# A change to a kernel

A Trainium2 kernel in raw Bass. Each change is traced through the code before it is run; then its result is given, and at the end why.

## The inputs

The reference program's inputs, by name, type and shape:

~~~text
L0_attn_x: float32 [8, 512, 128]
L0_attn_alpha: float32 []
L0_attn_Wq: float32 [128, 128]
L0_attn_bq: float32 [128]
L0_attn_Wk: float32 [128, 128]
L0_attn_bk: float32 [128]
L0_attn_Wv: float32 [128, 128]
L0_attn_bv: float32 [128]
L0_attn_W_o: float32 [16, 8, 8]
L0_attn_Wfc: float32 [128, 128]
L0_attn_bfc: float32 [128]
L0_ffn_router_w: float32 [8, 128]
L0_ffn_expert_bias: float32 [8]
L0_ffn_w1: float32 [8, 256, 128]
L0_ffn_w3: float32 [8, 256, 128]
L0_ffn_w2: float32 [8, 128, 256]
L0_ffn_sw1: float32 [2, 256, 128]
L0_ffn_sw3: float32 [2, 256, 128]
L0_ffn_sw2: float32 [2, 128, 256]
L1_attn_Wq: float32 [128, 128]
L1_attn_Wk: float32 [128, 128]
L1_attn_Wv: float32 [128, 128]
L1_attn_Wo: float32 [128, 128]
L1_ffn_w_g: float32 [8, 128]
L1_ffn_c_fc: float32 [8, 128, 512]
L1_ffn_c_proj: float32 [8, 512, 128]
~~~

## The kernel

This version passes the check below. Parts that the changes do not touch are left out, as marked.

~~~python
from contextlib import ExitStack
import concourse.bass as bass
from concourse import mybir
ALU = mybir.AluOpType
ACT = mybir.ActivationFunctionType
AX = mybir.AxisListType
F32 = mybir.dt.float32
F32R = mybir.dt.float32r
BF16 = mybir.dt.bfloat16
I32 = mybir.dt.int32
P = 128
B, S, D = 8, 512, 128
TOK = B * S
TPC = S // P
TILES = TOK // P
H, HD = 16, 8
E = 8
# ... lines 18 to 20 left out
U0, U1 = NSH + E, E
CAP = int(1.25 * TOK * 2 / E)
EPS = 1e-5
NEG = -1e30
WIN = 2 * P
HALO = 64
# ... lines 27 to 29 left out
def macaron(nc, x, alpha, w_qkv0, bias_rows0, wo0, wo0_t, wfc0, router0, expert_bias, up0, down0,
            w_qkv1, wo1, router1, up1, down1, out, stop_after=99):
    ctx = ExitStack()
    with ctx:
        def sb(name, shape, dt=F32, stack=ctx):
            return stack.enter_context(nc.sbuf_tensor(name, shape, dt))
        def sem(name):
            return ctx.enter_context(nc.semaphore(name))
        ps = ctx.enter_context(nc.psum_tensor("ps", [P, 8, 512], F32))
        X = sb("X", [P, TILES, D])
        XT = sb("XT", [P, TOK])
        up1_hi = sb("up1_hi", [P, U1, HID1], F32R)
        up1_lo = sb("up1_lo", [P, U1, HID1], F32R)
        dn1 = sb("dn1", [P, U1, HB1, D])
        ident = sb("ident", [P, P])
        ident_b = sb("ident_b", [P, P], BF16)
        before = sb("before", [P, P], BF16)
        ones_b = sb("ones_b", [P, P], BF16)
# ... lines 48 to 54 stand in the diff
        bn = sb("bn", [P, TPC, 6])
        mv = sb("mv", [P, TPC, 2])
        var_eps = sb("var_eps", [P, TPC])
        rstd = sb("rstd", [P, TPC])
        xn = sb("xn", [P, TPC, D])
        xT_c = sb("xT_c", [P, S])
        alpha_s = sb("alpha_s", [P, 1])
        col = sb("col", [P, 24])
        load = {k: sem(f"load_{k}") for k in ("x", "up0", "up1", "rest", "small")}
        staged_free = sem("staged_free")
        consts_ready = sem("consts_ready")
        bar = sem("phase_barrier")
        stored = sem("stored")
        step = sem("route_step")
        names = ["P", "F0a", "A0", "F0b", "F1a", "A1", "F1b"]
        sems = {}
# ... lines 71 to 77 stand in the diff
                          "oT_tr", "oT_ready", "o_done", "x_added", "dg_done", "dp_ready", "u_ready", "y_ready",
                          "s_ready", "t_ready", "pvh_done", "y_exp"]
            sems[n] = {k: sem(f"{n}_{k}") for k in kinds if not (k == "x" or (n == "A0" and k in (
                "dg_done", "dp_ready", "u_ready", "y_ready", "s_ready", "t_ready", "pvh_done", "y_exp")) or (n == "A1" and k in (
                    "sc_done", "sc_free", "m_ready", "q2_tr", "q2_copied", "st_done", "p_ready", "pv_done")))}
        ENGINES = 4
# ... lines 84 to 90 stand in the diff
            eng.drain()
            for t in range(TPC):
# ... lines 93 to 133 stand in the diff
            eng.sem_inc(s["tr_done"], 1)
        def norm_credits_scalar(eng, s):
            eng.sem_inc(s["xt_copied"], 2)
# ... lines 137 to 155 stand in the diff
                            j = e * HB + hb
                            eng.wait_ge(free, c * (U * HB) + j + 1)
# ... lines 158 to 169 stand in the diff
                        eng.wait_ge(s["acc_done"], c * U + d + 1)
                        for t in range(TPC):
                            for hb in range(HB):
                                last = eng.matmul(ps[:, 4 + d % 2, t * P:(t + 1) * P],
# ... lines 174 to 181 stand in the diff
            if lay == 1:
                eng.sem_inc(s["act_done"], RING)
            eng.preload_act_table(ACT.Silu)
            with eng.Fori(0, B) as c:
                for j in range(U * HB):
                    n = c * (U * HB) + j
                    eng.wait_ge(s["up_done"], n + 1)
# ... lines 189 to 196 stand in the diff
                norm_credits_vector(eng, s, nxt)
            eng.sem_inc(s["h_ready"], RING)
            eng.sem_inc(s["acc_done"], 2)
            more = RING if lay == 1 else 0
            with eng.Fori(0, B) as c:
                eng.drain()
                eng.tensor_copy(cw_c[:, :, :], cw[:, bass.ds(TPC * c, TPC), :])
                for e in range(U + 1):
                    if e < U:
                        eng.wait_ge(s["dn_done"], c * U + e + 1)
                        for hb in range(HB):
                            j = e * HB + hb
                            eng.wait_ge(s["act_done"], c * (U * HB) + j + 1 + more)
                            a = act_out[:, j % RING, :]
                            b = ps[:, (j * G + 1) % 4, :] if lay == 0 else a
                            eng.tensor_tensor(hT[:, e % 2, hb, :], a, b, ALU.mult).then_inc(s["h_ready"], 1)
                    if e > 0:
                        d = e - 1
                        eng.drain()
                        eng.wait_ge(s["dn_done"], c * U + d + 3)
                        for t in range(TPC):
                            x_t = X[:, bass.ds(TPC * c + t, 1), :].rearrange("p a d -> p (a d)")
                            routed = d - (U - E)
                            last = eng.scalar_tensor_tensor(
                                out=x_t if d == U - 1 else acc[:, t, :],
                                in0=ps[:, 4 + d % 2, t * P:(t + 1) * P],
# ... lines 223 to 234 stand in the diff
                return a.unsqueeze(2).to_broadcast([P, TILES, E])
            src = logits
            for k in range(2):
                eng.tensor_reduce(m[:, k, :], src[:, :, :], AX.X, ALU.max)
                eng.drain()
                eng.tensor_tensor(work[:, 0], src[:, :, :], be(m[:, k, :]), ALU.is_equal)
                eng.drain()
                eng.tensor_tensor(work[:, 1], work[:, 0], incr[:, :].unsqueeze(1).to_broadcast([P, TILES, E]), ALU.mult)
                eng.drain()
                eng.tensor_reduce(m[:, 2, :], work[:, 1], AX.X, ALU.max)
# ... lines 245 to 247 left out
                if k == 0:
                    eng.scalar_tensor_tensor(out=work[:, 2].rearrange("p t e -> p (t e)"),
                                             in0=oh[:, 0].rearrange("p t e -> p (t e)"), scalar=NEG,
                                             in1=logits[:, :, :].rearrange("p t e -> p (t e)"),
                                             op0=ALU.mult, op1=ALU.add)
                    eng.drain()
                    src = work[:, 2]
            eng.tensor_tensor(ex[:, 0, :], m[:, 1, :], m[:, 0, :], ALU.subtract).then_inc(step, 1)
# ... lines 256 to 259 left out
            eng.tensor_scalar(ex[:, 2, :], ex[:, 1, :], 1.0, None, ALU.add)
# ... lines 261 to 265 left out
            if lay == 1:
                eng.wait_ge(step, n + 4)
                w3 = ps[:, 0, :].rearrange("p (k e t) -> p k e t", k=2, e=E)
                t3 = ps[:, 1, :].rearrange("p (k e t) -> p k e t", k=2, e=E)
# ... lines 270 to 272 left out
                for e in range(E):
                    eng.tensor_tensor_scan(cum[:, e, :], ones_f[:, 0:2 * TILES], tot[:, e].rearrange("p k t -> p (k t)"),
                                           0.0, ALU.mult, ALU.add)
                eng.drain()
                eng.tensor_tensor(cum[:, :, :], cum[:, :, :], tot[:, :, :, :].rearrange("p e k t -> p e (k t)"),
                                  ALU.subtract)
                eng.drain()
                for k in range(2):
                    eng.tensor_tensor(rank[:, k], cum[:, :, k * TILES:(k + 1) * TILES].rearrange("p e t -> p t e"),
                                      w3[:, k].rearrange("p e t -> p t e"), ALU.add)
# ... lines 283 to 291 left out
            eng.tensor_tensor(work[:, 2], work[:, 0], work[:, 1], ALU.add)
# ... lines 293 to 306 left out
        def route_buffers(stack, phase):
            def b(name, shape, dt=F32):
                return sb(f"{phase}_{name}", shape, dt, stack)
            return [b("r_work", [P, 3, TILES, E]), b("r_oh", [P, 2, TILES, E]), b("r_ohb", [P, 2, E, TILES], BF16),
                    b("r_m", [P, 3, TILES]), b("r_ex", [P, 3, TILES]), b("r_pr", [P, 2, TILES]),
                    b("r_rank", [P, 2, TILES, E]), b("r_tot", [P, E, 2, TILES]), b("r_cum", [P, E, 2 * TILES]), incr]
        out_w1 = sb("out_w1", [P, D])
        qkv_w1_s = sb("qkv_w1_s", [P, 3 * D])
        incr = sb("incr", [P, E])
# ... lines 316 to 318 left out
        def project_tensor(eng, s, c, lay):
            eng.wait_ge(s["xs_ready"], c + 1)
            for t in range(TPC):
                if t >= 2:
                    eng.wait_ge(s["asm_done"], c * TPC + t - 1)
                eng.matmul(ps[:, 6 + t % 2, 0:3 * D], xT_c[:, t * P:(t + 1) * P], qkv_w[lay][:, :],
# ... lines 325 to 329 left out
        def tail_tensor(eng, s, c, lay, OT, on, oT):
            for t in range(TPC):
# ... lines 332 to 334 left out
                for g in range(4):
                    last = eng.transpose(ps[:, 4, g * P:(g + 1) * P], OT[:, g, t * P:(t + 1) * P], ident[:, :])
                last.then_inc(s["on_tr"], 1)
# ... lines 338 to 342 left out
        def tail_vector(eng, s, c, lay, on, rden):
            for t in range(TPC):
# ... lines 345 to 348 left out
                eng.tensor_tensor(on[:, :].rearrange("p (h d) -> p h d", d=HD), v[:, :, 0:HD],
                                  rden[:, :].unsqueeze(2).to_broadcast([P, H, HD]), ALU.mult).then_inc(s["on_ready"], 1)
                eng.wait_ge(s["o_done"], c * TPC + t + 1)
                x_t = X[:, bass.ds(TPC * c + t, 1), :].rearrange("p a d -> p (a d)")
                if lay == 0:
                    eng.tensor_tensor(x_t, x_t, bfc[:, :], ALU.add)
                    eng.drain()
                eng.tensor_tensor(x_t, x_t, ps[:, 5, P:2 * P], ALU.add).then_inc(s["x_added"], 1)
# ... lines 357 to 365 left out
        with ExitStack() as st:
            stage = sb("stage", [P, U0 * 2 * HID0], F32, st)
            stage1 = sb("stage1", [P, U1 * HID1], F32, st)
            wo_bd = sb("wo_bd", [P, P], F32, st)
            iota_i = sb("iota_i", [P, E], I32, st)
            def body(block):
                s = sems["P"]
                @block.sync
                def _(eng):
                    eng.dma_start(X[:, :, :], x).then_inc(load["x"], 16)
# ... lines 376 to 382 stand in the diff
                    eng.wait_ge(consts_ready, 1)
                    for h in range(H):
                        eng.dma_start(wo_t[h * HD:(h + 1) * HD, h * HD:(h + 1) * HD], wo0_t[h]).then_inc(load["small"], 16)
                    eng.dma_start(stage[:, :], up0).then_inc(load["up0"], 16)
                    eng.dma_start(dn0[:, :, :, :], down0).then_inc(load["rest"], 16)
                    eng.dma_start(stage1[:, :], up1).then_inc(load["up1"], 16)
                    eng.dma_start(dn1[:, :, :, :], down1).then_inc(load["rest"], 16)
                @block.gpsimd
                def _(eng):
                    eng.memset(wo_t[:, :], 0.0)
                    eng.drain().then_inc(consts_ready, 1)
                    eng.memset(ident[:, :], 0.0)
# ... lines 395 to 400 stand in the diff
                                      pattern=[[-1, P]], channel_multiplier=1)
                    eng.affine_select(out=before[:, :], in_=ones_b[:, :], compare_op=ALU.is_gt, fill=0.0, base=0,
                                      pattern=[[1, P]], channel_multiplier=-1)
                    eng.drain()
                    eng.tensor_copy(ident_b[:, :], ident[:, :])
                    eng.tensor_copy(incr[:, :], iota_i[:, :])
                    eng.drain().then_inc(consts_ready, 1)
                    with eng.Fori(0, B) as c:
                        norm_gpsimd(eng, s, c)
                    eng.wait_ge(load["up1"], 16)
                    eng.tensor_copy(up1_hi[:, :, :].rearrange("p u n -> p (u n)"), stage1[:, :])
                    eng.drain()
                    eng.tensor_tensor(up1_lo[:, :, :].rearrange("p u n -> p (u n)"), stage1[:, :],
                                      up1_hi[:, :, :].rearrange("p u n -> p (u n)").bitcast(F32), ALU.subtract)
                    barrier(eng, 0)
                @block.tensor
                def _(eng):
                    norm_credits_tensor(eng, s)
                    eng.wait_ge(consts_ready, 2)
                    eng.wait_ge(load["small"], 16 * (12 + H))
                    with eng.Fori(0, B) as c:
                        norm_tensor(eng, s, c, 0)
                    eng.matmul(ps[:, 0, 0:D], wo_t[:, :], wfc[:, :], start=True, stop=True).then_inc(step, 1)
                    barrier(eng, 0)
                @block.scalar
# ... lines 426 to 432 stand in the diff
                @block.vector
                def _(eng):
                    norm_credits_vector(eng, s, 0)
# ... lines 436 to 442 stand in the diff
                    eng.drain()
                    eng.tensor_tensor(up0_lo[:, :, :].rearrange("p u n -> p (u n)"), stage[:, :],
                                      up0_hi[:, :, :].rearrange("p u n -> p (u n)").bitcast(F32), ALU.subtract)
                    eng.wait_ge(load["rest"], 32)
                    barrier(eng, 0)
            run("P", body)
        state = {"step": 1, "bar": 1}
        def ffn_phase(name, lay, nxt):
            s = sems[name]
            n0, b0 = state["step"], state["bar"]
            state["step"] += ROUTE_STEPS[lay]
            state["bar"] += 1
# ... lines 455 to 462 stand in the diff
                with ExitStack() as st2:
                    buf = route_buffers(st2, name)
                    route_done = sem(f"{name}_route_done")
                    def body_r(block):
# ... lines 467 to 473 stand in the diff
                        def _(eng):
                            route_scalar(eng, buf, n0)
                            eng.drain().then_inc(route_done, 1)
                            eng.wait_ge(route_done, 3)
                        @block.tensor
                        def _(eng):
                            route_tensor(eng, buf, n0, lay)
                            eng.drain().then_inc(route_done, 1)
                            eng.wait_ge(route_done, 3)
                    run(name, body_r)
# ... lines 484 to 490 stand in the diff
                        ffn_scalar(eng, s, lay, act_out, nxt)
                        barrier(eng, b0)
                    @block.vector
                    def _(eng):
                        ffn_vector(eng, s, lay, act_out, hT, acc, nxt)
# ... lines 496 to 502 stand in the diff
            lo, hi = max(0, t * P - HALO), min(S, t * P - HALO + WIN)
            return lo, hi, lo - (t * P - HALO), hi - (t * P - HALO)
        def unit_head(u, r, b):
            return 2 * (u // 2) + r, 2 * (u % 2) + b
        def attn0():
            name, lay, nxt = "A0", 0, 0
            s = sems[name]
            b0, n0 = state["bar"], state["step"]
            state["bar"] += 1
            state["step"] += 5
            with ExitStack() as st:
                def ab(n, shape, dt=F32):
                    return sb(f"{name}_{n}", shape, dt, st)
                xa = ab("xa", [P, S])
                QA = ab("QA", [P, TPC, H, 32], F32R)
                KA = ab("KA", [P, TPC, H, 32], F32R)
                VA = ab("VA", [P, TPC, H, 32])
                QT = ab("QT", [P, 4, S], F32R)
                KT = ab("KT", [P, 4, S], F32R)
                PT = ab("PT", [P, 2, 2, 2, WIN])
                OT = ab("OT", [P, 4, S])
# ... lines 524 to 532 left out
                def body(block):
                    @block.gpsimd
                    def _(eng):
# ... lines 536 to 542 left out
                        with eng.Fori(0, B) as c:
                            norm_gpsimd(eng, s, c)
                        barrier(eng, b0)
                    @block.scalar
                    def _(eng):
# ... lines 548 to 552 left out
                        eng.sem_inc(s["p_ready"], 2)
                        with eng.Fori(0, B) as c:
                            eng.activation(xa[:, :], XT[:, bass.ds(c * S, S)], ACT.Copy).then_inc(s["xs_ready"], 1)
                            for t in range(TPC):
                                eng.wait_ge(s["qk_tr"], c * TPC + t + 1)
                                for bank, dst in ((4, QT), (5, KT)):
                                    eng.activation(dst[:, :, t * P:(t + 1) * P],
                                                   ps[:, bank, :].rearrange("p (g q) -> p g q", g=4),
# ... lines 561 to 563 left out
                                eng.activation(QT[:, :, t * P:(t + 1) * P],
                                               ps[:, 4, :].rearrange("p (g q) -> p g q", g=4),
                                               ACT.Copy).then_inc(s["q2_copied"], 1)
                            for n in range(4 * TPC):
                                _, _, w0, w1 = window(n % TPC)
                                b = 2 * (n % 2)
                                eng.wait_ge(s["st_done"], c * 16 + n + 1)
                                eng.wait_ge(s["pv_done"], c * 16 + n + 1)
                                eng.activation(PT[:, n % 2, :, :, w0:w1],
# ... lines 573 to 579 stand in the diff
                        norm_credits_vector(eng, s, nxt)
                        eng.sem_inc(s["sc_free"], 2)
                        ends = XT[:, :].rearrange("p (b s) -> p b s", b=B)
                        eng.wait_ge(step, n0 + 1)
                        eng.tensor_tensor(col[:, 0:B], ends[:, :, S - 1], ends[:, :, S - 2], ALU.subtract)
                        eng.tensor_scalar(col[:, 18:19], col[:, 17:18], 1.0, None, ALU.add)
                        eng.drain()
                        eng.scalar_tensor_tensor(out=col[:, 8:16], in0=col[:, 0:B], scalar=-1.0, in1=col[:, 0:B],
                                                 op0=ALU.mult, op1=ALU.max)
                        eng.reciprocal(col[:, 19:20], col[:, 18:19])
                        eng.drain()
                        eng.tensor_reduce(col[:, 16:17], col[:, 8:16], AX.X, ALU.add)
                        eng.tensor_scalar(col[:, 20:21], col[:, 19:20], -1.0, 1.0, ALU.mult, ALU.add)
                        eng.drain()
                        eng.tensor_tensor(col[:, 18:19], col[:, 20:21], col[:, 8:9], ALU.mult)
                        eng.tensor_scalar(col[:, 21:22], col[:, 16:17], col[:, 19:20], 1.0 / (B * D), ALU.mult, ALU.mult)
                        eng.drain()
                        eng.scalar_tensor_tensor(out=col[:, 20:21], in0=col[:, 18:19], scalar=ident[:, 0:1],
                                                 in1=col[:, 21:22], op0=ALU.mult, op1=ALU.add)
# ... lines 599 to 607 left out
                        eng.tensor_scalar(col[:, 18:19], col[:, 22:23], 1.0, None, ALU.add)
# ... lines 609 to 611 left out
                        eng.tensor_scalar(col[:, 21:22], col[:, 19:20], 96.0, 24.0, ALU.mult, ALU.add)
# ... lines 613 to 615 left out
                        with eng.Fori(0, B) as c:
                            for t in range(TPC):
                                eng.wait_ge(s["pj_done"], c * TPC + t + 1)
                                pj = ps[:, 6 + t % 2, :]
                                eng.scalar_tensor_tensor(out=qs[:, 0, :], in0=pj[:, 0:D], scalar=INV_SQRT,
                                                         in1=bq_s[:, :], op0=ALU.mult, op1=ALU.add)
                                eng.tensor_tensor(qs[:, 1, :], pj[:, D:2 * D], bk[:, :], ALU.add)
                                eng.tensor_tensor(VA[:, t, :, 0:HD], pj[:, 2 * D:3 * D].rearrange("p (h d) -> p h d", d=HD),
                                                  bv[:, :].rearrange("p (h d) -> p h d", d=HD), ALU.add)
# ... lines 625 to 632 left out
                                eng.tensor_tensor(QA[:, t, :, 2 * HD:3 * HD], q3, QA[:, t, :, 0:HD].bitcast(F32),
                                                  ALU.subtract)
                                eng.tensor_tensor(KA[:, t, :, HD:2 * HD], k3, KA[:, t, :, 0:HD].bitcast(F32),
                                                  ALU.subtract)
                                eng.drain().then_inc(s["asm_done"], 1)
                            for n in range(4 * TPC):
# ... lines 639 to 642 left out
                                eng.tensor_reduce(
                                    nmax[:, t, g // 2, :, g % 2, :].rearrange("p r b -> p b r"),
                                    ps[:, b:b + 2, :].rearrange("p b (r w) -> p b r w", r=2)[:, :, :, w0:w1],
                                    AX.X, ALU.max, negate=True).then_inc(s["sc_free"], 1)
                                if g == 3:
                                    m16 = nmax[:, t].rearrange("p g r j b -> p (g r j b)").unsqueeze(2)
                                    eng.drain()
                                    eng.tensor_copy(QA[:, t, :, 24:25], m16)
                                    eng.drain()
                                    eng.tensor_tensor(QA[:, t, :, 25:26], m16, QA[:, t, :, 24:25].bitcast(F32),
                                                      ALU.subtract)
                                    eng.drain().then_inc(s["m_ready"], 1)
                            for g in range(4):
# ... lines 656 to 662 stand in the diff
                        norm_credits_tensor(eng, s)
                        eng.sem_inc(s["qk_copied"], 2)
                        eng.sem_inc(s["q2_copied"], 1)
                        eng.sem_inc(s["pv_done"], 2)
                        eng.wait_ge(step, n0 + 2)
                        eng.matmul(ps[:, 0, 0:1], ones_f[:, :], col[:, 20:21], start=True, stop=True).then_inc(step, 1)
                        eng.wait_ge(step, n0 + 5)
                        eng.wait_ge(pad_ready, 1)
                        def scores(bank, lhs, rhs, rows, u, t):
                            lo, hi, w0, w1 = window(t)
                            for r in range(2):
                                for b in range(2):
                                    g, j = unit_head(u, r, b)
                                    eng.matmul(ps[:, bank + b, r * WIN + w0:r * WIN + w1],
                                               lhs[32 * j:32 * j + rows, g, t * P:(t + 1) * P],
                                               rhs[32 * j:32 * j + rows, g, lo:hi], start=True, stop=False)
                                for b in range(2):
                                    last = eng.matmul(ps[:, bank + b, r * WIN + w0:r * WIN + w1], ident_b[:, :],
                                                      mask[:, w0:w1], start=False, stop=True)
                            return last
                        with eng.Fori(0, B) as c:
                            eng.wait_ge(s["lg_copied"], c + 1)
# ... lines 685 to 690 left out
                            for t in range(TPC):
                                eng.wait_ge(s["asm_done"], c * TPC + t + 1)
                                eng.wait_ge(s["qk_copied"], 2 * (c * TPC + t) + 2)
                                for bank, src in ((4, QA), (5, KA)):
                                    for g in range(4):
                                        last = eng.transpose(
                                            ps[:, bank, g * P:(g + 1) * P],
                                            src[:, t, 4 * g:4 * g + 4, :].rearrange("p h r -> p (h r)").bitcast(F32),
                                            ident[:, :])
                                last.then_inc(s["qk_tr"], 1)
                            eng.wait_ge(s["qk_copied"], 2 * TPC * (c + 1) + 2)
                            for t in range(TPC + 1):
# ... lines 703 to 707 left out
                                if t > 0:
                                    eng.wait_ge(s["m_ready"], c * TPC + t)
                                    eng.wait_ge(s["q2_copied"], c * TPC + t)
                                    for g in range(4):
                                        last = eng.transpose(
# ... lines 713 to 715 left out
                                    last.then_inc(s["q2_tr"], 1)
                            eng.wait_ge(s["q2_copied"], TPC * (c + 1) + 1)
                            for n in range(4 * TPC + 1):
# ... lines 719 to 721 left out
                                if n > 0:
                                    u, t = (n - 1) // 4, (n - 1) % 4
                                    lo, hi, w0, w1 = window(t)
# ... lines 725 to 727 left out
                                    for r in range(2):
                                        for b in range(2):
                                            g, j = unit_head(u, r, b)
                                            last = eng.matmul(ps[32 * j:32 * j + 32, 6 + r, lo:hi], VA[:, t, 4 * g + j, :],
                                                              PT[:, (n - 1) % 2, b, r, w0:w1], start=(t == 0),
                                                              stop=(t == TPC - 1), skip_group_check=True)
                                    last.then_inc(s["pv_done"], 1)
                            tail_tensor(eng, s, c, lay, OT, on, oT)
                            norm_tensor(eng, s, c, nxt)
                        barrier(eng, b0)
                run(name, body)
        def attn1():
            name, lay, nxt = "A1", 1, 1
# ... lines 741 to 745 left out
            with ExitStack() as st:
                def ab(n, shape, dt=F32):
                    return sb(f"{name}_{n}", shape, dt, st)
                QA = ab("QA", [P, H, 64], F32R)
                KA = ab("KA", [P, H, 64], F32R)
                VA = ab("VA", [P, TPC, H, 32])
                QT = ab("QT", [P, GR, S], F32R)
                KT = ab("KT", [P, GR, S], F32R)
                OT = ab("OT", [P, 4, S])
                Um = ab("U", [P, UR, TPC, S])
                Y = ab("Y", [P, YR, TPC, S])
                dpos = ab("dpos", [P, 2, S])
# ... lines 758 to 765 left out
                def body(block):
                    @block.gpsimd
                    def _(eng):
# ... lines 769 to 777 left out
                        eng.sem_inc(s["t_ready"], UR)
                        with eng.Fori(0, B) as c:
                            for h in range(H):
                                eng.wait_ge(s["s_ready"], c * H + h + 1)
                                y = Y[:, h % YR].rearrange("p t q -> p (t q)")
                                eng.tensor_tensor(y, y, Um[:, h % UR].rearrange("p t q -> p (t q)"),
                                                  ALU.add).then_inc(s["t_ready"], 1)
                            norm_gpsimd(eng, s, c)
                        barrier(eng, b0)
                    @block.scalar
                    def _(eng):
                        norm_credits_scalar(eng, s)
                        eng.sem_inc(s["dp_ready"], 2)
                        with eng.Fori(0, B) as c:
                            eng.activation(xa, XT[:, bass.ds(c * S, S)], ACT.Copy).then_inc(s["xs_ready"], 1)
                            for t in range(TPC):
                                for n, dst in enumerate((QT, KT)):
                                    eng.wait_ge(s["qk_tr"], 2 * (c * TPC + t) + n + 3)
                                    eng.activation(dst[:, :, t * P:(t + 1) * P],
                                                   ps[:, 4:6, :].rearrange("p b (g q) -> p (b g) q", q=P),
                                                   ACT.Copy).then_inc(s["qk_copied"], 1)
                            for pair in range(H // 2 + 1):
# ... lines 800 to 807 left out
                                    for h in (2 * pair - 2, 2 * pair - 1):
                                        y = Y[:, h % YR].rearrange("p t q -> p (t q)")
                                        eng.wait_ge(s["t_ready"], c * H + h + 1 + UR)
                                        eng.activation(y, y, ACT.Ln, bias=1.0)
                                        eng.drain()
                                        eng.activation(y, y, ACT.Exp, scale=-1.0).then_inc(s["y_exp"], 1)
                                if pair < H // 2:
                                    for h in (2 * pair, 2 * pair + 1):
                                        y = Y[:, h % YR].rearrange("p t q -> p (t q)")
# ... lines 817 to 823 stand in the diff
                        norm_credits_vector(eng, s, nxt)
                        eng.sem_inc(s["u_ready"], 2)
                        eng.wait_ge(pad_ready, 1)
                        def split(dst_hi, dst_lo, src):
                            for d in dst_hi:
                                eng.tensor_copy(d, src)
                            eng.drain()
                            eng.tensor_tensor(dst_lo, src, dst_hi[0].bitcast(F32), ALU.subtract)
                        with eng.Fori(0, B) as c:
                            for t in range(TPC):
# ... lines 834 to 841 left out
                                eng.tensor_reduce(nrm[:, 0], sq[:, :, :].rearrange("p a (h d) -> p a h d", d=HD), AX.X,
                                                  ALU.add)
# ... lines 844 to 846 left out
                                eng.tensor_scalar(nrm[:, 1], nrm[:, 0], -1.0, 1.0, ALU.mult, ALU.add)
# ... lines 848 to 852 left out
                                eng.tensor_tensor(nrm[:, 5], nrm[:, 1], nrm[:, 4], ALU.add)
# ... lines 854 to 865 left out
                                def q1(i):
                                    return nrm[:, i, 0].unsqueeze(2)
                                def k1(i):
                                    return nrm[:, i, 1].unsqueeze(2)
# ... lines 870 to 880 left out
                                for n in range(2):
                                    eng.tensor_scalar(KA[:, :, 38 + n:39 + n], k1(2 + n), -FAR, FAR, ALU.mult, ALU.add)
                                eng.drain().then_inc(s["asm_done"], 1)
                            for h in range(H):
# ... lines 885 to 891 left out
                                eng.drain()
                                eng.wait_ge(s["pvh_done"], c * (H // 2) + h // 2 + 1)
                                u = Um[:, h % UR].rearrange("p t q -> p (t q)")
                                eng.scalar_tensor_tensor(out=Y[:, h % YR].rearrange("p t q -> p (t q)"), in0=u, scalar=2.0,
                                                         in1=u, op0=ALU.add, op1=ALU.mult).then_inc(s["y_ready"], 1)
                                if h % 4 == 3 and h > 4:
                                    g = h // 4 - 1
                                    eng.wait_ge(s["pvh_done"], c * (H // 2) + 2 * g + 4)
                                    eng.tensor_copy(OT[:, g, :], ps[:, 6 + g % 2, :]).then_inc(s["ot_copied"], 1)
# ... lines 901 to 907 stand in the diff
                            eng.wait_ge(s["asm_done"], c * TPC + t + 1)
                            eng.wait_ge(s["qk_copied"], 2 * (c * TPC + t) + n + 1)
                            for g in range(GR):
                                last = eng.transpose(
                                    ps[:, 4 + g // 4, (g % 4) * P:(g % 4 + 1) * P],
                                    src[:, 2 * g:2 * g + 2, :].rearrange("p h r -> p (h r)").bitcast(F32), ident[:, :])
                            last.then_inc(s["qk_tr"], 1)
                    @block.tensor
                    def _(eng):
                        norm_credits_tensor(eng, s)
                        eng.sem_inc(s["qk_tr"], 2)
                        eng.sem_inc(s["qk_copied"], 1)
                        eng.sem_inc(s["pvh_done"], 2)
                        with eng.Fori(0, B) as c:
                            eng.wait_ge(s["lg_copied"], c + 1)
# ... lines 923 to 932 left out
                            for pair in range(H // 2 + 1):
# ... lines 934 to 944 left out
                                if pair > 0:
# ... lines 946 to 950 left out
                                    for kt in range(TPC):
                                        for h in (h0, h0 + 1):
                                            j = 32 * (h % 4)
                                            last = eng.matmul(ps[j:j + 32, 6 + g % 2, :], VA[:, kt, h, :],
                                                              Y[:, h % YR, kt, :], start=(kt == 0), stop=(kt == TPC - 1))
                                    last.then_inc(s["pvh_done"], 1)
                            tail_tensor(eng, s, c, lay, OT, on, oT)
                            norm_tensor(eng, s, c, nxt)
                        barrier(eng, b0)
                run(name, body)
        phases = [("F0a", lambda: ffn_phase("F0a", 0, None)), ("A0", lambda: attn0()),
                  ("F0b", lambda: ffn_phase("F0b", 0, 1)), ("F1a", lambda: ffn_phase("F1a", 1, None)),
                  ("A1", lambda: attn1()), ("F1b", lambda: ffn_phase("F1b", 1, "end"))]
# ... lines 964 to 971 left out
        with nc.Block() as block:
            @block.sync
            def _(eng):
                eng.wait_ge(bar, ENGINES * state["bar"])
                eng.dma_start(out, X[:, :, :]).then_inc(stored, 16)
                eng.wait_ge(stored, 16)
def kernel(stop_after=99, **inputs):
# ... lines 979 to 989 left out
    arrays = {
# ... lines 991 to 998 left out
        "expert_bias": a["L0_ffn_expert_bias"].reshape(1, 8),
# ... lines 1000 to 1017 left out
~~~

## The check

Each version is built for the chip and then run in the instruction-level simulator with its race detector on. The run must end, and the outputs must be finite and agree with the reference within bounds. A version can fail by a data race, a semaphore race, a deadlock, NaN or inf, wrong values, a read of memory that it has not written, or a refusal by the build. The simulator fills memory that was never written with NaN and refuses most reads of bytes that still belong to an earlier tile.

## Change 1, to the kernel above

~~~diff
--- before.py
+++ after.py
@@ -48,7 +48,7 @@
         ones_f = sb("ones_f", [P, P])
         half_neg = sb("half_neg", [P, TPC])
         rw = [sb("rw0", [P, E]), sb("rw1", [P, E])]
-        ebias = sb("ebias", [P, E])
+        ebias = sb("ebias", [P, 2, E])
         logits = sb("logits", [P, TILES, E])
         cw = sb("cw", [P, TILES, E])
         cw_c = sb("cw_c", [P, TPC, E])
@@ -71,7 +71,7 @@
         for n in names:
             kinds = ["tr_done", "xt_copied", "lg_done", "lg_copied", "var_ready", "rstd_ready", "xn_ready"]
             if n[0] == "F":
-                kinds += ["up_done", "act_done", "h_ready", "dn_done", "acc_done"]
+                kinds += ["xs_free", "split_done", "up_done", "act_done", "h_ready", "dn_done", "acc_done"]
             if n[0] == "A":
                 kinds += ["xs_ready", "pj_done", "asm_done", "qk_tr", "qk_copied", "sc_done", "sc_free", "m_ready",
                           "q2_tr", "q2_copied", "st_done", "p_ready", "pv_done", "ot_copied", "on_tr", "on_ready",
@@ -84,7 +84,9 @@
         def barrier(eng, k):
             eng.drain().then_inc(bar, 1)
             eng.wait_ge(bar, ENGINES * (k + 1))
-        def norm_vector(eng, s, c, lay):
+        def tiles_of(c):
+            return X[:, bass.ds(TPC * c, TPC), :]
+        def norm_stats_vector(eng, s, i, c):
             eng.drain()
             for t in range(TPC):
                 eng.bn_stats(bn[:, t, :], X[:, bass.ds(TPC * c + t, 1), :].rearrange("p a d -> p (a d)"))
@@ -93,41 +95,39 @@
                 eng.bn_aggr(mv[:, t, :], bn[:, t, :])
             eng.drain()
             eng.tensor_scalar(var_eps[:, :], mv[:, :, 1], EPS, None, ALU.add).then_inc(s["var_ready"], 1)
-            eng.wait_ge(s["rstd_ready"], c + 1)
-            eng.wait_ge(s["tr_done"], c + 1)
+        def norm_apply_vector(eng, s, i, c):
+            eng.wait_ge(s["rstd_ready"], i + 1)
+            eng.wait_ge(s["tr_done"], i + 1)
             for t in range(TPC):
                 last = eng.tensor_scalar(xn[:, t, :], X[:, bass.ds(TPC * c + t, 1), :].rearrange("p a d -> p (a d)"),
                                          mv[:, t, 0:1], rstd[:, t:t + 1], ALU.subtract, ALU.mult)
             last.then_inc(s["xn_ready"], 1)
-            if lay is not None:
-                eng.wait_ge(s["lg_done"], c + 1)
-                lg = ps[:, 7, 0:TPC * E].rearrange("p (t e) -> p t e", e=E)
-                dst = logits[:, bass.ds(TPC * c, TPC), :]
-                if lay == 0:
-                    eng.tensor_tensor(dst, lg, ebias[:, :].unsqueeze(1).to_broadcast([P, TPC, E]),
-                                      ALU.add).then_inc(s["lg_copied"], 1)
-                else:
-                    eng.tensor_copy(dst, lg).then_inc(s["lg_copied"], 1)
-        def norm_gpsimd(eng, s, c):
-            eng.wait_ge(s["var_ready"], c + 1)
+        def norm_logits_vector(eng, s, i, c, lay):
+            eng.wait_ge(s["lg_done"], i + 1)
+            lg = ps[:, 7, 0:TPC * E].rearrange("p (t e) -> p t e", e=E)
+            dst = logits[:, bass.ds(TPC * c, TPC), :]
+            eng.tensor_tensor(dst, lg, ebias[:, lay, :].unsqueeze(1).to_broadcast([P, TPC, E]),
+                              ALU.add).then_inc(s["lg_copied"], 1)
+        def norm_gpsimd(eng, s, i):
+            eng.wait_ge(s["var_ready"], i + 1)
             eng.tensor_tensor(rstd[:, :], var_eps[:, :], half_neg[:, :], ALU.pow).then_inc(s["rstd_ready"], 1)
-        def norm_tensor(eng, s, c, lay):
-            eng.wait_ge(s["xn_ready"], c + 1)
-            eng.wait_ge(s["xt_copied"], 2 * c + 2)
+        def norm_turn_tensor(eng, s, i):
+            eng.wait_ge(s["xn_ready"], i + 1)
+            eng.wait_ge(s["xt_copied"], 2 * i + 2)
             for t in range(TPC):
                 last = eng.transpose(ps[:, 6, t * P:(t + 1) * P], xn[:, t, :], ident[:, :])
             last.then_inc(s["tr_done"], 1)
+        def norm_logits_tensor(eng, s, i, lay):
+            eng.wait_ge(s["xt_copied"], 2 * i + 4)
+            eng.wait_ge(s["lg_copied"], i + 1)
+            for t in range(TPC):
+                last = eng.matmul(ps[:, 7, t * E:(t + 1) * E], xT_c[:, t * P:(t + 1) * P], rw[lay][:, :],
+                                  start=True, stop=True)
+            last.then_inc(s["lg_done"], 1)
+        def norm_scalar(eng, s, i, c, lay):
+            eng.wait_ge(s["tr_done"], i + 2)
             if lay is not None:
-                eng.wait_ge(s["xt_copied"], 2 * c + 4)
-                eng.wait_ge(s["lg_copied"], c + 1)
-                for t in range(TPC):
-                    last = eng.matmul(ps[:, 7, t * E:(t + 1) * E], xT_c[:, t * P:(t + 1) * P], rw[lay][:, :],
-                                      start=True, stop=True)
-                last.then_inc(s["lg_done"], 1)
-        def norm_scalar(eng, s, c, lay):
-            eng.wait_ge(s["tr_done"], c + 2)
-            if lay is not None:
-                eng.wait_ge(s["lg_copied"], c + 1)
+                eng.wait_ge(s["lg_copied"], i + 1)
             eng.activation(xT_c[:, :], ps[:, 6, :], ACT.Copy).then_inc(s["xt_copied"], 1)
             eng.activation(XT[:, bass.ds(c * S, S)], ps[:, 6, :], ACT.Copy).then_inc(s["xt_copied"], 1)
         def norm_credits_tensor(eng, s):
@@ -137,19 +137,37 @@
         def norm_credits_vector(eng, s, lay):
             if lay is not None:
                 eng.sem_inc(s["lg_copied"], 1)
+        def norm_vector(eng, s, i, c, lay):
+            norm_stats_vector(eng, s, i, c)
+            norm_apply_vector(eng, s, i, c)
+            if lay is not None:
+                norm_logits_vector(eng, s, i, c, lay)
+        def norm_tensor(eng, s, i, lay):
+            norm_turn_tensor(eng, s, i)
+            if lay is not None:
+                norm_logits_tensor(eng, s, i, lay)
+        def last_chunk(c):
+            return (c + (B - 1)) % B
         def ffn_shape(lay):
             return (U0, HB0, 2, 2) if lay == 0 else (U1, HB1, 1, 4)
-        def ffn_split(eng, XH, XL):
-            eng.tensor_copy(XH[:, :], XT[:, :])
+        def split_gpsimd(eng, s, XS, i, c):
+            eng.wait_ge(s["xs_free"], i + 1)
+            hi = XS[:, bass.ds((i % 2) * 2 * S, S)]
+            lo = XS[:, bass.ds((i % 2) * 2 * S + S, S)]
+            xt = XT[:, bass.ds(c * S, S)]
+            eng.tensor_copy(hi, xt)
             eng.drain()
-            eng.tensor_tensor(XL[:, :], XT[:, :], XH[:, :].bitcast(F32), ALU.subtract)
-            eng.drain()
-        def ffn_tensor(eng, s, lay, XH, XL, hT, w_hi, w_lo, dn, nxt):
+            eng.tensor_tensor(lo, xt, hi.bitcast(F32), ALU.subtract).then_inc(s["split_done"], 1)
+        def ffn_tensor(eng, s, lay, XS, hT, w_hi, w_lo, dn, nxt):
             U, HB, G, RING = ffn_shape(lay)
             free = s["h_ready"] if lay == 0 else s["act_done"]
             norm_credits_tensor(eng, s)
             eng.sem_inc(s["dn_done"], 2)
+            eng.sem_inc(s["xs_free"], 2)
             with eng.Fori(0, B) as c:
+                eng.wait_ge(s["split_done"], c + 1)
+                xh = XS[:, bass.ds((c % 2) * 2 * S, S)]
+                xl = XS[:, bass.ds((c % 2) * 2 * S + S, S)]
                 for e in range(U + 1):
                     if e < U:
                         for hb in range(HB):
@@ -158,12 +176,12 @@
                             for g in range(G):
                                 bank = (j * G + g) % 4
                                 cols = slice((hb * G + g) * P, (hb * G + g + 1) * P)
-                                rows = bass.ds(c * S, S)
-                                eng.matmul(ps[:, bank, :], w_lo[:, e, cols], XH[:, rows], start=True, stop=False)
-                                eng.matmul(ps[:, bank, :], w_hi[:, e, cols], XL[:, rows], start=False, stop=False)
-                                last = eng.matmul(ps[:, bank, :], w_hi[:, e, cols], XH[:, rows],
-                                                  start=False, stop=True)
+                                eng.matmul(ps[:, bank, :], w_lo[:, e, cols], xh, start=True, stop=False)
+                                eng.matmul(ps[:, bank, :], w_hi[:, e, cols], xl, start=False, stop=False)
+                                last = eng.matmul(ps[:, bank, :], w_hi[:, e, cols], xh, start=False, stop=True)
                             last.then_inc(s["up_done"], 1)
+                        if e == U - 1:
+                            eng.nop().then_inc(s["xs_free"], 1)
                     if e > 0:
                         d = e - 1
                         eng.wait_ge(s["h_ready"], c * (U * HB) + (d + 1) * HB + RING)
@@ -174,8 +192,13 @@
                                                   hT[:, d % 2, hb, t * P:(t + 1) * P], dn[:, d, hb, :],
                                                   start=(hb == 0), stop=(hb == HB - 1))
                         last.then_inc(s["dn_done"], 1)
-                if nxt != "end":
-                    norm_tensor(eng, s, c, nxt)
+                    if nxt != "end":
+                        if e == 3:
+                            norm_turn_tensor(eng, s, c)
+                        if e == 5 and nxt is not None:
+                            norm_logits_tensor(eng, s, c, nxt)
+            if nxt != "end":
+                norm_tensor(eng, s, B, nxt)
         def ffn_scalar(eng, s, lay, act_out, nxt):
             U, HB, G, RING = ffn_shape(lay)
             norm_credits_scalar(eng, s)
@@ -189,8 +212,10 @@
                     eng.wait_ge(s["h_ready"], n + 1)
                     eng.activation(act_out[:, j % RING, :], ps[:, (j * G) % 4, :],
                                    ACT.Silu if lay == 0 else ACT.Relu).then_inc(s["act_done"], 1)
-                if nxt != "end":
-                    norm_scalar(eng, s, c, nxt)
+                    if nxt != "end" and j == 5 * HB - 1:
+                        norm_scalar(eng, s, c, last_chunk(c), nxt)
+            if nxt != "end":
+                norm_scalar(eng, s, B, B - 1, nxt)
         def ffn_vector(eng, s, lay, act_out, hT, acc, nxt):
             U, HB, G, RING = ffn_shape(lay)
             if nxt != "end":
@@ -223,12 +248,23 @@
                                 scalar=cw_c[:, t, routed:routed + 1] if routed >= 0 else 0.5,
                                 in1=x_t if d == 0 else acc[:, t, :], op0=ALU.mult, op1=ALU.add)
                         last.then_inc(s["acc_done"], 1)
+                    if nxt != "end":
+                        if e == 0:
+                            norm_stats_vector(eng, s, c, last_chunk(c))
+                        if e == 2:
+                            norm_apply_vector(eng, s, c, last_chunk(c))
+                        if e == 6 and nxt is not None:
+                            norm_logits_vector(eng, s, c, last_chunk(c), nxt)
+            if nxt != "end":
+                norm_vector(eng, s, B, B - 1, nxt)
+        def ffn_gpsimd(eng, s, XS, nxt):
+            split_gpsimd(eng, s, XS, 0, 0)
+            with eng.Fori(0, B) as c:
                 if nxt != "end":
-                    norm_vector(eng, s, c, nxt)
-        def ffn_gpsimd(eng, s, nxt):
+                    norm_gpsimd(eng, s, c)
+                split_gpsimd(eng, s, XS, c + 1, (c + 1) % B)
             if nxt != "end":
-                with eng.Fori(0, B) as c:
-                    norm_gpsimd(eng, s, c)
+                norm_gpsimd(eng, s, B)
         def route_vector(eng, buf, n, lay):
             work, oh, oh_b, m, ex, pr, rank, tot, cum, incr = buf
             def be(a):
@@ -376,7 +412,7 @@
                     for dst, src in ((rw[0], router0), (rw[1], router1), (wfc, wfc0), (qkv_w[0], w_qkv0),
                                      (qkv_w[1], w_qkv1), (out_w[1], wo1)):
                         eng.dma_start(dst[:, :], src).then_inc(load["small"], 16)
-                    eng.dma_start(ebias[:, :], expert_bias.to_broadcast([P, E])).then_inc(load["small"], 16)
+                    eng.dma_start(ebias[:, 0, :], expert_bias.to_broadcast([P, E])).then_inc(load["small"], 16)
                     eng.dma_start(alpha_s[:, :], alpha.to_broadcast([P, 1])).then_inc(load["small"], 16)
                     for n, dst in enumerate((bq_s, bk, bv, bfc)):
                         eng.dma_start(dst[:, :], bias_rows0[n:n + 1, :].to_broadcast([P, D])).then_inc(load["small"], 16)
@@ -395,6 +431,7 @@
                     eng.memset(ones_f[:, :], 1.0)
                     eng.memset(ones_b[:, :], 1.0)
                     eng.memset(half_neg[:, :], -0.5)
+                    eng.memset(ebias[:, 1, :], 0.0)
                     eng.iota(iota_i[:, :], pattern=[[-1, E]], base=E, channel_multiplier=0)
                     eng.drain()
                     eng.affine_select(out=ident[:, :], in_=ident[:, :], compare_op=ALU.not_equal, fill=1.0, base=0,
@@ -426,7 +463,7 @@
                 def _(eng):
                     norm_credits_scalar(eng, s)
                     with eng.Fori(0, B) as c:
-                        norm_scalar(eng, s, c, 0)
+                        norm_scalar(eng, s, c, c, 0)
                     eng.wait_ge(step, 1)
                     eng.activation(out_w[0][:, :], ps[:, 0, 0:D], ACT.Copy)
                     barrier(eng, 0)
@@ -436,7 +473,7 @@
                     eng.wait_ge(load["x"], 16)
                     eng.wait_ge(load["small"], 16 * (12 + H))
                     with eng.Fori(0, B) as c:
-                        norm_vector(eng, s, c, 0)
+                        norm_vector(eng, s, c, c, 0)
                     eng.tensor_scalar(bq_s[:, :], bq_s[:, :], INV_SQRT, None, ALU.mult)
                     eng.wait_ge(load["up0"], 16)
                     eng.tensor_copy(up0_hi[:, :, :].rearrange("p u n -> p (u n)"), stage[:, :])
@@ -455,8 +492,7 @@
             U, HB, G, RING = ffn_shape(lay)
             w_hi, w_lo, dn = (up0_hi, up0_lo, dn0) if lay == 0 else (up1_hi, up1_lo, dn1)
             with ExitStack() as st:
-                XH = sb(f"{name}_xh", [P, TOK], F32R, st)
-                XL = sb(f"{name}_xl", [P, TOK], F32R, st)
+                XS = sb(f"{name}_xs", [P, 2 * 2 * S], F32R, st)
                 act_out = sb(f"{name}_act", [P, RING, S], F32, st)
                 acc = sb(f"{name}_acc", [P, TPC, D], F32, st)
                 hT = sb(f"{name}_hT", [P, 2, HB, S], F32, st)
@@ -467,7 +503,6 @@
                         @block.vector
                         def _(eng):
                             route_vector(eng, buf, n0, lay)
-                            ffn_split(eng, XH, XL)
                             eng.drain().then_inc(route_done, 1)
                             eng.wait_ge(route_done, 3)
                         @block.scalar
@@ -484,7 +519,7 @@
                 def body(block):
                     @block.tensor
                     def _(eng):
-                        ffn_tensor(eng, s, lay, XH, XL, hT, w_hi, w_lo, dn, nxt)
+                        ffn_tensor(eng, s, lay, XS, hT, w_hi, w_lo, dn, nxt)
                         barrier(eng, b0)
                     @block.scalar
                     def _(eng):
@@ -496,7 +531,7 @@
                         barrier(eng, b0)
                     @block.gpsimd
                     def _(eng):
-                        ffn_gpsimd(eng, s, nxt)
+                        ffn_gpsimd(eng, s, XS, nxt)
                         barrier(eng, b0)
                 run(name, body)
         def window(t):
@@ -573,7 +608,7 @@
                                                ps[:, b:b + 2, :].rearrange("p b (r w) -> p b r w", r=2)[:, :, :, w0:w1],
                                                ACT.Exp).then_inc(s["p_ready"], 1)
                             tail_scalar(eng, s, c, OT, oT)
-                            norm_scalar(eng, s, c, nxt)
+                            norm_scalar(eng, s, c, c, nxt)
                         barrier(eng, b0)
                     @block.vector
                     def _(eng):
@@ -656,7 +691,7 @@
                                 eng.wait_ge(s["pv_done"], c * 16 + 8 * (g // 2) + 8 + 2)
                                 eng.tensor_copy(OT[:, g, :], ps[:, 6 + g % 2, :]).then_inc(s["ot_copied"], 1)
                             tail_vector(eng, s, c, lay, on, rden)
-                            norm_vector(eng, s, c, nxt)
+                            norm_vector(eng, s, c, c, nxt)
                         barrier(eng, b0)
                     @block.tensor
                     def _(eng):
@@ -817,7 +852,7 @@
                                         eng.wait_ge(s["y_ready"], c * H + h + 1)
                                         eng.activation(y, y, ACT.Sqrt).then_inc(s["s_ready"], 1)
                             tail_scalar(eng, s, c, OT, oT)
-                            norm_scalar(eng, s, c, nxt)
+                            norm_scalar(eng, s, c, c, nxt)
                         barrier(eng, b0)
                     @block.vector
                     def _(eng):
@@ -901,7 +936,7 @@
                             eng.wait_ge(s["pvh_done"], (c + 1) * (H // 2) + 2)
                             eng.tensor_copy(OT[:, 3, :], ps[:, 7, :]).then_inc(s["ot_copied"], 1)
                             tail_vector(eng, s, c, lay, on, rden)
-                            norm_vector(eng, s, c, nxt)
+                            norm_vector(eng, s, c, c, nxt)
                         barrier(eng, b0)
                     def turn(eng, c, t):
                         for n, src in enumerate((QA, KA)):
~~~

### Trace

1. The diff, hunk by hunk.
- `ebias` becomes `[P, 2, E]`. The DMA fills row 0 and a gpsimd memset fills row 1.
- F phases gain semaphores `xs_free` and `split_done`.
- The norm helpers are split into stats, apply, logits and turn, with a count `i` apart from the chunk `c`. Lay 1 logits now add `ebias[:, 1]`.
- `last_chunk(c)` is (c+7)%8.
- `ffn_split` (vector, whole XT) becomes `split_gpsimd`, per chunk, into the two halves of `XS` `[P, 2048]`.
- `ffn_tensor` waits `split_done` and raises `xs_free` on a `nop`. Norm work moves to e==3 and e==5, plus a tail with i=8.
- `ffn_scalar` does norm work after j==5*HB-1, and `ffn_vector` at e==0, 2 and 6. `ffn_gpsimd` interleaves norm and split.
- XH and XL are removed. Attention and P calls pass `c, c`.

2. Signatures and new names. `norm_vector(eng, s, c, c, nxt)` and `norm_scalar(eng, s, c, c, nxt)` match. `norm_tensor(eng, s, c, nxt)` and `norm_gpsimd(eng, s, c)` match their new forms. `ebias[:, 1, :]` is zeroed in P by gpsimd before `barrier(eng, 0)` and first read in F0b, after that barrier. Row 0 is awaited by `load["small"], 16 * (12 + H)`, and the number of DMAs is unchanged.

3. Space and operand rules. XH and XL took 2*4096*4 = 32768 bytes per partition; XS takes 8192, so space shrinks. Gpsimd already writes F32R in P (`up1_hi`, `up1_lo`). Split touches SBUF only, so the ban on gpsimd in PSUM is respected. Eight semaphores are added (two for each of four F phases). The printed total is about 130, below the 256 on the core, of which some are reserved.

4. At c=0 the norm handles chunk 7, whose FFN has not run. Does that spoil the input of chunk 7? XT chunk 7 at entry is the normalised X chunk 7 from the previous phase, and X is unchanged at that point, so `norm_scalar` rewrites the same value. Logits chunk 7 may be overwritten, but routing has already formed `cw`. The tail call with i=8 and chunk 7 then writes the final values. No wrong value results.

5. Norm counts with credits. `tr_done` has credit 1, so scalar's `i + 2` needs i+1 turns. At i=8 it needs 10 = 1+9. `xt_copied` has credit 2: turn i=8 needs 18 = 2+16, and logits need 20 = 2+18. `lg_copied` has credit 1: i=8 needs 9 = 1+8. `lg_done` is 9 after nine logit groups. The counts fit.

6. Can the in-loop norm deadlock? At chunk c, vector's e=2 apply waits `rstd_ready` c+1 and `tr_done` c+1, the latter met by the previous turn. Gpsimd first passes split(c), needing `xs_free` c+1, which chunk c-2's nop supplies (credits 2), then `var_ready` c+1 from e=0. The tensor turn at e=3 needs that apply. Vector's e=2 needs downs only through d=1, which tensor issues at its e=2. Scalar's norm after the last activation of e=4 needs only the turn. Tensor's logits after e=5 need scalar's copies, and scalar comes to them as soon as the e=4 ups are done. Vector at e=6 needs d=5, issued by tensor at e=6 after the logits. No cycle appears; both U values exceed 6.

7. Norm buffers. `var_eps` is rewritten only after vector waited `rstd_ready`. `xn` is rewritten after `tr_done`, `xT_c` after `lg_copied` where logits read it. Bank 6 is refilled after `xt_copied` 2i+2 and bank 7 after `lg_copied` i+1. FFN work uses banks 0 to 5. `norm_stats_vector` starts with a drain, so X chunk c-1 is complete.

8. XT hazards between scalar and gpsimd. Scalar writes chunk c-1 during c; split(c-1) read it before `split_done` c, on which the matmuls behind scalar's `up_done` waited. Scalar's c=0 write of chunk 7 precedes split(7): turn i=1 waits both copies, vector's chunk 2 apply waits that turn, and `norm_gpsimd(6)` waits a later `var_ready`. Split(8) reads chunk 0, written at c=1, through the same chain. Its result is unused. Closed when `nxt != "end"`; in F1b nothing writes XT.

9. Fill order of XS. Split(0) raises `split_done` to 1 and tensor's c=0 waits 1; c=7 waits 8, from split(7). The `hi` copy is drained before `lo` posts. No never-written read.

10. Release order of XS. Split(i) overwrites half i%2, last read by the up matmuls of chunk i-2. It waits `xs_free` i+1: split(2) waits 3 = 2+1, from chunk 0. The increment is `eng.nop().then_inc(s["xs_free"], 1)`, not on a matmul. The Trainium skill's PSUM page says a nop is a sequencer instruction whose increment can fire once prior instructions are dispatched, while a matmul is still in flight, so it is not a completion signal. Does anything else order the matmuls before the overwrite?

11. Phases F0a, F0b and F1a. Before split(2), gpsimd runs `norm_gpsimd(eng, s, 1)`, waiting `var_ready` 2, which vector posts in chunk 1 after all `act_done` waits of chunk 0. Scalar posted those after `up_done` of chunk 0's last matmul. The order holds through engine-attached increments.

12. Phase F1b has `nxt == "end"`. Gpsimd then runs `split_gpsimd(eng, s, XS, 0, 0)` and eight further splits with no norm wait. For split(2) the only tie to chunk 0's matmuls is the nop. Before the nop, tensor's last `free` wait is `act_done` with RING=4 credits: for the group j it guarantees activations only through j-4. The last four up groups of e=7 (U=8, G=1) are therefore not known complete, and they read `xh` and `xl` in half 0. Split(2)'s `eng.tensor_copy(hi, xt)` writes those bytes. The deleted code had no such hazard, since XH and XL were filled once before `route_done`.

13. Could PE order close this? In-order completion is stated for matmuls among themselves, and a nop is excluded from that. No drain stands between the last matmul and the nop. The down matmuls of d=U-1 come after the nop, so their `h_ready` wait does not help. The same shape recurs for split(3) through split(8).

14. Weighing. The norm rearrangement, counts and XT rewrites hold. The one open access is XS in F1b, a gpsimd write against in-flight matmul reads released only by a nop. If the simulator credits a nop with the engine's earlier completions, the version would pass; by the stated rule it is an unordered write after read. The forecast is a data race on XS in F1b.

Verdict before the run: it fails with a data race (chance of passing: 42 in 100).

### Result

The version failed with a data race.

~~~text
RaceCondition: Single-core race (core 0)
WRITE(F1b_xs) without proper synchronization with prior op READ(F1b_xs) which is PE instruction #10966, but this WRITE is only synchronized with PE instructions through #10938.
Prior Instruction I-6864 :  PE Matmult out=[dt.float32@ps_set+1536:[[4096, 128], [1, 512]]] in=[dt.float32r@F1b_xs_set:R[PE_tmp_6546][[2048, 128], [1, 512]], dt.float32r@up1_hi_set+3968:[[4096, 128], [1, 128]]] start_tensor_calc=False stop_tensor_calc=True tile_size=(128, 128) tile_position=(0, 0)  update:S[F1b_up_done]++1
Current Instruction I-7363 :  PL TensorCopy out=[dt.float32r@F1b_xs_set:R[Pool_tmp_7382][[2048, 128], [1, 512]]] in=[dt.float32@XT_set:R[Pool_tmp_7372][[4096, 128], [1, 512]]] 
~~~

## Trying a fix

Step 12 found it. The reader, PE #10966, carries `up_done` and reads `up1_hi` at 3968, e=7's last group; the writer is split's `F1b_xs` copy. Synchronisation reaches #10938, 28 earlier, fitting e=6's last up matmul. `xs_free` must signal completion: `drain` replaces `nop`, keeping every count.

~~~diff
--- before.py
+++ after.py
@@ -182,5 +182,5 @@
                             last.then_inc(s["up_done"], 1)
                         if e == U - 1:
-                            eng.nop().then_inc(s["xs_free"], 1)
+                            eng.drain().then_inc(s["xs_free"], 1)
                     if e > 0:
                         d = e - 1
~~~

The drain posts `xs_free` only after all up matmuls of the chunk have completed, so split(i), waiting for i + 1, follows every read of its half in chunk i-2. One increment per chunk and the two credits stay, no buffer grows, and the drain waits on no other engine, so no cycle arises. The remaining risk is a second fault in F1b hidden behind the race, or wrong values at the end; both look unlikely. Chance of passing: 90 in 100.

The patched version passed the check.

The run confirms that a drain's increment orders chunk reads before `split_gpsimd` overwrites their half, with finite, correct outputs; the patched version was not run on a chip. The patch cures the fault but adds more order than needed: tensor empties once a chunk in all four FFN phases, though step 11 finds three of them already ordered.

## Why change 1 failed

The deciding rule is from the Trainium skill's PSUM page: an increment on a nop can fire while an earlier matmul is still in flight, whereas a drain waits for the engine to go fully idle. Before the change `ffn_split` filled `XH` and `XL` once, ahead of `route_done`, and nothing refilled them while matmuls read them. By that rule a chip could also overwrite operands being read; harm there was not run.

The trace in hindsight. The forecast before the first run was right. Steps 10 and 12 decided it, and both hold, as does step 11 for the three phases with a `var_ready` chain. The result settles step 14's doubt: the checker does not credit a nop with the matmuls issued before it. The patched version's pass agrees with steps 5 to 8 on the norm counts and the XT rewrites, in the simulator only. Step 6 is wrong in one detail: scalar's norm does not need only the turn, since where `lay` is not None `norm_scalar` also waits for `lg_copied` at `i + 1`. The credit, or vector's `e == 6` of the previous chunk, meets that wait, so no cycle follows. The line that sets `HB1` was left out, but the weights' row length in the message, 4096 elements over 8 units, gives 512 columns or four groups of 128 a unit. The distance of 28 then recounts as the 12 up matmuls of e=7 and, before them, the 16 down matmuls of d=5. That puts the synchronised point at the last up matmul of e=6, which is the j-4 of step 12.

To carry over. When a change replaces a buffer filled once by a ring freed through a semaphore, check that the freeing increment sits on an instruction of the reading engine that completes no earlier than the last reader, on a drain of that engine, or on an instruction behind a wait for such an increment. An increment on a nop serves only where another wait, or a drain in front of the nop, already covers those reads, so check the phase variant in which the other waits drop out.
